# Vision transformer layer with patch embedding, attention and capacity-limited expert routing

A Trainium2 kernel in raw Bass, and a series of changes to it. Each change is traced through the code, then its result is given.

The kernel embeds and normalises the image patches in groups, runs attention image by image with `run_images`, then scatters one record per token into `records`, sorted by expert. A planning phase on `dve`, with sums on `pe`, searches for each expert's capacity limit and builds the tables `rowt`, `expt` and `tct`. `run_tiles` then takes 106 tiles of 128 records through the expert's two matrix products, and `pool` scatters the result rows to `out`. Each engine runs its own program, and named semaphores counted per image or per tile order them. Buffers are indexed by the step's parity `p`, or by `r` of four slots, and a wait on an earlier step's count guards each reuse.

## The inputs

The reference program's inputs, by name, type and shape:

~~~text
x: float32 [64, 3, 224, 224]
cls_tok: float32 [1, 1, 192]
L0_tok_ln_gamma: float32 [3840]
L0_tok_ln_beta: float32 [3840]
L0_tok_W: float32 [3840, 192]
L0_tok_b: float32 [192]
L0_attn_W_qkv: float32 [192, 576]
L0_attn_b_qkv: float32 [576]
L0_attn_W_out: float32 [192, 192]
L0_attn_b_out: float32 [192]
L0_ffn_switch_w: float32 [192, 8]
L0_ffn_switch_b: float32 [8]
L0_ffn_w1: float32 [8, 192, 768]
L0_ffn_b1: float32 [8, 768]
L0_ffn_w2: float32 [8, 768, 192]
L0_ffn_b2: float32 [8, 192]
~~~

## The kernel

This version passes the check below. Parts that the changes do not touch are left out, as marked.

~~~python
from contextlib import ExitStack
import concourse.bass as bass
from concourse import mybir
F32, F16, U32 = mybir.dt.float32, mybir.dt.float16, mybir.dt.uint32
ALU, ACT, AX = mybir.AluOpType, mybir.ActivationFunctionType, mybir.AxisListType
P = 128
IMAGES, SIDE, PATCH, CH = 64, 14, 16, 3
PATCHES = SIDE * SIDE
TOK = PATCHES + 1
REST = PATCHES - P
D, HEADS, HD = 192, 12, 16
TERMS = PATCH * PATCH * CH * 5
KP, KT, SHIFTS = 121, 8, 5
GT = 256
GROUPS = IMAGES * PATCHES // GT
EXPERTS, FF = 8, 768
NTOK = IMAGES * TOK
CAP = int(1.25 * NTOK / EXPERTS)
REC = 196
EPS = 1e-5
NW = 3 * D + D + EXPERTS
W_OUT, W_SW = 3 * D, 4 * D
FAR = float(1 << 22)
TILES = (NTOK + EXPERTS * (P - 1)) // P
REGION = (NTOK // P + 3) * P
DUMMY = EXPERTS * REGION
CHUNK = NTOK // 16
FT = FF // P
STEPS = 29
C_ID, C_TRI, C_COS, C_SIN, C_MULT, C_TOKN, C_VALID, C_FAR, C_SLOT, C_IOTA = 0, 128, 256, 1024, 1792, 1793, 1795, 1797, 1799, 1807
N_CONST = 1816
K_BLOCK, K_BEFORE, K_UPTO, K_IOTA, K_IOTA128, K_SEL, K_TAIL = 0, 128, 256, 384, 512, 640, 648
K_FIRST, K_CODE, K_REGION, K_EXPERT, K_PAD, N_CONST3 = 656, 657, 658, 659, 660, 661
def after(*steps):
    done, total = {}, 0
    for s in steps:
        name, n = s if isinstance(s, tuple) else (s, 1)
        total += n
        done[name] = total
    return done
PLAN = after("onef", "one788", ("prow", 6), "pe_e", "n_cnt", "n_e", "ntile", "dn", "end", "tails", "start", "g_cnt", "tie", "tied",
             "room", "lim", "cut_cnt", "sel_a", "vrow", "sel", ("vals", 3), "cut", "vals_all", ("tables", 3))
SUMS = after("n", "end", "tail", "g", "before", "cut", "table")
class Sems:
    def __init__(self, nc, ctx):
        self._made, self._nc, self._ctx = {}, nc, ctx
    def __getitem__(self, name):
        if name not in self._made:
            self._made[name] = self._ctx.enter_context(self._nc.semaphore(name))
        return self._made[name]
def wait(eng, sem, value):
    if not (isinstance(value, int) and value <= 0):
        eng.wait_ge(sem, value)
def build(nc, xt, wraw, graw, braw, tokb, cls, wqkv, bqkv, wout, bout, wsw, bsw, w1, b1, w2, b2, consts, consts3, out):
    ctx = ExitStack()
    with ctx:
        sb = lambda name, shape, dt=F32: area.enter_context(nc.sbuf_tensor(name, shape, dt))
        area = ctx
        S = Sems(nc, ctx)
        hp = nc.dram_tensor("hp", (IMAGES * PATCHES, D), F32).ap()
# ... lines 61 to 65 left out
        ps = ctx.enter_context(nc.psum_tensor("ps", [P, 8, 512], F32))
# ... lines 67 to 121 left out
        records = nc.dram_tensor("records", (DUMMY + P, REC), F32).ap()
        pflat = nc.dram_tensor("pflat", (2, IMAGES, TOK), F32).ap()
# ... lines 124 to 158 left out
        hl = sb("hl", [P, 2, FF], F16)
        small = sb("small", [P, 2, 8])
        keepp = sb("keepp", [P, 4, 2])
        base = sb("base", [P, 4, D])
        orow = sb("orow", [P, 2, D])
        block = ctx.enter_context(nc.Block())
        def run_images(eng, step):
            for s in range(3):
                step(s, s % 2, s // 2)
            with eng.Fori(0, (IMAGES - 4) // 2) as i:
                step(2 * i + 3, 1, i + 1)
                step(2 * i + 4, 0, i + 2)
            for s in range(IMAGES - 1, IMAGES + 1):
                step(s, s % 2, s // 2)
        def carried(eng):
            eng.sem_inc(S["carried"], 1)
        def front(s):
            return not isinstance(s, int) or s < IMAGES
        def back(s):
            return not isinstance(s, int) or s > 0
        def groups(eng, body):
            for g in range(3):
                body(g, g % 2, g // 2)
            with eng.Fori(0, (GROUPS - 3) // 2) as i:
                body(2 * i + 3, 1, i + 1)
                body(2 * i + 4, 0, i + 2)
        @block.sync
        def _(sp):
            sp.dma_start(wr[:, :, :, :], wraw).then_inc(S["w_in"], 16)
            sp.dma_start(gb[:, 0, :, :], graw).then_inc(S["g_in"], 16)
            sp.dma_start(gb[:, 1, :, :], braw).then_inc(S["b_in"], 16)
            sp.dma_start(cst[:, :], consts).then_inc(S["c_in"], 16)
            sp.dma_start(brow0[:, :], tokb.partition_broadcast(P)).then_inc(S["tb_in"], 16)
            def load(g, p, half):
                wait(sp, S["acc"], 2 * (g - 1))
                wait(sp, S["sq"], g - 1)
                sp.dma_start(xb[:, p, :, :], xt[bass.ds(g, 1), :, :, :].rearrange("g p k t -> (g p) k t")).then_inc(S[f"x_in{p}"], 16)
            groups(sp, load)
            sp.wait_ge(S["wz"], 1)
            for c, n, w, b in ((0, 3 * D, wqkv, bqkv), (W_OUT, D, wout, bout), (W_SW, EXPERTS, wsw, bsw)):
# ... lines 199 to 201 left out
                for r in (64, 96):
                    sp.dma_start(wstage[r:r + 1, 2, c:c + n], b.rearrange("(a n) -> a n", a=1)).then_inc(S["ws_in"], 16)
            sp.wait_ge(S["mem"], 1)
            for q in range(2):
                sp.dma_start(hx[REST:REST + 1, q, 1, :], cls).then_inc(S["cls_in"], 16)
            sp.wait_ge(S["hp_out0"], 16 * ((GROUPS + 1) // 2))
            sp.wait_ge(S["hp_out1"], 16 * (GROUPS // 2))
            def image_in(s, p, half):
                if front(s):
                    wait(sp, S["h2"], s - 1)
                    sp.dma_start(hx[:, p, 0, :], hp[bass.ds(PATCHES * s, P), :]).then_inc(S[f"h_in{p}"], 16)
                    sp.dma_start(hx[0:REST, p, 1, :], hp[bass.ds(PATCHES * s + P, REST), :]).then_inc(S[f"h_in{p}"], 16)
            run_images(sp, image_in)
        @block.gpsimd
        def _(pool):
            pool.memset(mhalf[:, :], -0.5).then_inc(S["mhalf"], 1)
            pool.wait_ge(S["mhalf"], 1)
            def power(g, p, half):
                pool.wait_ge(S["var"], g + 1)
                pool.tensor_tensor(xst[:, p, 3, :], xst[:, p, 2, :], mhalf[:, :], ALU.pow).then_inc(S["rstd"], 1)
# ... lines 222 to 227 left out
            pool.memset(va[:, :, :, :, HD:HD + 1].rearrange("p a t h r -> p (a t) h r"), 1.0).then_inc(S["one"], 1)
            pool.memset(ctxt[:, :, :], 1.0).then_inc(S["one"], 1)
            pool.memset(oneh[:, :], 1.0).then_inc(S["one"], 1)
            pool.wait_ge(S["c_in"], 16)
            pool.tensor_copy(tokn[:, :], cst[:, C_TOKN:C_TOKN + 2]).then_inc(S["one"], 1)
            pool.wait_ge(S["one"], 8)
            pool.drain().then_inc(S["mem"], 1)
            groups(pool, power)
            pool.wait_ge(S["wst"], 6)
            def step(s, p, half):
                k, kp, kh = s - 1, 1 - p, (half if p else half - 1)
                if front(s):
                    pool.wait_ge(S["ln1_var"], s + 1)
                    pool.tensor_tensor(rstd1[:, :], mve[:, 0, :], mhalf[:, :], ALU.pow).then_inc(S["ln1_rstd"], 1)
                    wait(pool, S["q2_ps"], 2 * (s - 1))
                    carried(pool)
                    pool.memset(qks[:, p, :, 0:HEADS, 3, 0:2], 0.0).then_inc(S["m_zero"], 1)
                    for t in range(2):
                        pool.wait_ge(S["qk_hi"], 2 * s + t + 1)
                        src = qk[:, t, :].rearrange("p (w h r) -> p w h r", w=2, r=HD)
                        both = qks[:, p, t, :, :, :].rearrange("p (w h) s r -> p w (h s r)", w=2)
                        hi = qks[:, p, t, :, 0, :].rearrange("p (w h) r -> p w h r", w=2)
                        for w in range(2):
                            pool.tensor_tensor(qks[:, p, t, HEADS * w:HEADS * (w + 1), 1 + w, :], src[:, w, :, :], hi[:, w, :, :],
                                               ALU.subtract).then_inc(S["qk_lo"], 1)
                if back(s):
                    wait(pool, S[f"sc_done{kp}"], 32 * kh)
                    carried(pool)
                    pool.tensor_copy(rec[:, kp, :, REC - 1].bitcast(U32), tokn[:, :]).then_inc(S["tok"], 1)
                    pool.wait_ge(S["tok"], 2 * k + 1)
                    carried(pool)
                    pool.tensor_scalar(tokn[:, :], tokn[:, :], float(TOK), None, ALU.add).then_inc(S["tok"], 1)
                    pool.wait_ge(S["ln2_var"], s)
                    pool.tensor_tensor(rec[:, kp, :, D + 1], mve[:, 1, :], mhalf[:, :], ALU.pow).then_inc(S["ln2_rstd"], 1)
                    pool.tensor_copy(rec[:, kp, :, D], mv[:, 1, :, 0]).then_inc(S["rec_m"], 1)
                    pool.wait_ge(S["prob"], s)
                    carried(pool)
                    pool.tensor_copy(pall[:, 0, :, bass.ds(k, 1)], rec[:, kp, :, D + 2:D + 3]).then_inc(S["pall"], 1)
                    pool.wait_ge(S["onehot"], s)
                    carried(pool)
                    pool.tensor_copy(pall[:, 1, :, bass.ds(k, 1)], code[:, 1, :].unsqueeze(2)).then_inc(S["pall"], 1)
                    wait(pool, S["prefix"], k)
                    pool.tensor_tensor(cum[:, kp, 1, :], cum[:, kp, 0, :], oh[:, kp, 0, :], ALU.add).then_inc(S["cum"], 1)
                    pool.wait_ge(S["cum"], 2 * k + 1)
                    pool.tensor_tensor(cum[:, 1 - kp, 0, :], cum[:, kp, 1, :], oh[:, kp, 1, :], ALU.add).then_inc(S["cum"], 1)
                    pool.wait_ge(S["slot"], s)
                    pool.wait_ge(S["tok"], 2 * k + 1)
                    pool.wait_ge(S["rec_m"], s)
                    pool.wait_ge(S["ln2_rstd"], s)
                    carried(pool)
                    for t in range(2):
                        pool.indirect_dma_start(records, bass.IndirectOffsetOnAxis(ap=idx[:, kp, t:t + 1], axis=0), rec[:, kp, t, :],
                                                None, bounds_check=EXPERTS * REGION - 1, oob_is_err=False).then_inc(S[f"sc_done{kp}"], 16)
            run_images(pool, step)
        @block.scalar
        def _(act):
            def store(g, p, half):
                act.wait_ge(S["ho"], 2 * (g + 1))
                act.dma_start(hp[bass.ds(GT * g, GT), :].rearrange("(t p) d -> p t d", p=P), ho[:, p, :, :]).then_inc(S[f"hp_out{p}"], 16)
            def square(g, p, half):
                act.wait_ge(S[f"x_in{p}"], 16 * (half + 1))
                wait(act, S["sqs"], g)
                act.activation(xsq[:, :, :], xb[:, p, :, :], ACT.Square).then_inc(S["sq"], 1)
                if not (isinstance(g, int) and g == 0):
                    store(g - 1, 1 - p, None)
            groups(act, square)
            store(GROUPS - 1, (GROUPS - 1) % 2, None)
            act.wait_ge(S["mem"], 1)
            def high(name, src):
                act.activation(st[name][:, :, 0, 0:D], src[:, :, :], ACT.Copy).then_inc(S[name + "_hi"], 1)
                act.activation(st[name][:, :, 1, D:256], src[:, :, P:D], ACT.Copy).then_inc(S[name + "_hi"], 1)
            def turned(name, half):
                act.activation(tt[name][:, :, 0:TOK], half[:, :, 0:TOK], ACT.Copy).then_inc(S[name + "_cp"], 1)
# ... lines 301 to 303 left out
                def exps(u):
                    act.wait_ge(S["st_ps"], 6 * k + u + 1)
                    wait(act, S["ctx_ps"], 3 * (k - 1) + u // 2 + 1)
                    g, kt = u // 2, u % 2
                    act.activation(pt[:, kt, 4 * g:4 * g + 4, :].rearrange("p (a c) n -> p a (c n)", a=2),
                                   ps[:, 2:4, 0:2 * TOK], ACT.Exp, scale=HD ** -0.5).then_inc(S["exp"], 1)
                def context(g):
                    act.wait_ge(S["ctx_ps"], 3 * k + g + 1)
                    wait(act, S["ct_ps"], 2 * k)
                    act.activation(ctxt[:, g, 0:TOK], ps[:, 5, 0:TOK], ACT.Copy).then_inc(S["ctx_cp"], 1)
                def keys(u):
                    act.wait_ge(S["k_ps"], 2 * s + u + 1)
                    wait(act, S["st_ps"], 6 * (s - 1))
                    act.activation(kms[0:64, p, 3 * u:3 * u + 3, 0, 0:TOK], half6[0:64, 0:3, 0:TOK], ACT.Copy).then_inc(S["k_cpa"], 1)
# ... lines 318 to 372 left out
        def _(pe):
# ... lines 374 to 397 left out
            groups(pe, product)
            pe.wait_ge(S["mem"], 1)
            pe.wait_ge(S["wst"], 9)
            pe.wait_ge(S["ho"], 2 * GROUPS)
            def turn(name, half):
                a = st[name]
                for t in range(2):
                    for c, src in enumerate((a[:, t, 0, 0:P], a[:, t, 1, 0:P], a[:, t, 1, P:256], a[:, t, 0, P:256])):
                        last = pe.transpose(half[:, c, t * P:(t + 1) * P], src, idh[:, :])
                return last
            def stacked(o, x, t, c, n):
                for i, (a, w) in enumerate(((0, 0), (0, 1), (1, 0), (2, 2), (3, 3))):
                    last = pe.matmul(o, tt[x][:, a, t * P:(t + 1) * P], wst[:, w, c:c + n], start=(i == 0), stop=(i == 4))
                return last
            def pairs(s, p, w, u, half):
                for i in range(3):
                    h = HEADS * w + 2 * (3 * u + i)
                    for t in range(2):
                        last = pe.transpose(half[:, i, t * P:(t + 1) * P], qks[:, p, t, h:h + 2, :, :].rearrange("p h s r -> p (h s r)"), idh[:, :])
                return last
# ... lines 418 to 420 left out
                def queries2(u):
                    pe.wait_ge(S["m_lo"], s)
                    if u == 0:
                        wait(pe, S["t3_cp"], k)
                    else:
                        pe.wait_ge(S["q2_cp"], 2 * k + 1)
                    pairs(k, kp, 0, u, half7).then_inc(S["q2_ps"], 1)
# ... lines 428 to 448 left out
                def project(t):
                    pe.wait_ge(S["t1_cp"], s + 1)
                    wait(pe, S["rope_b"], 2 * s + t)
                    stacked(ps[:, 4, 0:2 * D], "t1", t, 0, 2 * D).then_inc(S["qk_ps"], 1)
# ... lines 453 to 550 left out
        def _(dve):
# ... lines 552 to 554 left out
            for k in range(KT):
# ... lines 556 to 558 left out
                dve.wait_ge(S["wg"], k + 1)
                dve.tensor_reduce(wf[:, k, 0:D], wg[:, k % 2, :, :].rearrange("p s d -> p d s"), AX.X, ALU.add).then_inc(S["wf"], 1)
            dve.wait_ge(S["c_in"], 16)
            dve.tensor_copy(wf[:, :, D], cst[0:KP, C_MULT:C_MULT + 1].broadcast_to([KP, KT])).then_inc(S["ones"], 1)
            dve.wait_ge(S["bw"], 1)
            dve.wait_ge(S["tb_in"], 16)
            dve.tensor_tensor(brow[:, :], ps[:, 6, 0:D], brow0[:, :], ALU.add).then_inc(S["rows"], 1)
            dve.wait_ge(S["gs"], 1)
            dve.tensor_copy(gsum[:, :], ps[:, 7, 0:D]).then_inc(S["rows"], 1)
            dve.wait_ge(S["rows"], 2)
            def sums(g, p, half):
                dve.wait_ge(S["sq"], g + 1)
                wait(dve, S["acc"], 2 * g)
                dve.tensor_reduce(xss[:, :], xsq[:, :, :].rearrange("p k t -> p t k"), AX.X, ALU.add).then_inc(S["sqs"], 1)
            def finish(g, p, half):
                acc = ps[:, 2 * p:2 * p + 2, :]
                dve.wait_ge(S["acc"], 2 * (g + 1))
                dve.tensor_scalar(xst[:, p, 0, :], acc[:, :, D], -1.0 / TERMS, None, ALU.mult).then_inc(S["stat"], 1)
                dve.tensor_scalar(xst[:, p, 1, :], acc[:, :, D + 1], 1.0 / TERMS, None, ALU.mult).then_inc(S["stat"], 1)
                dve.wait_ge(S["stat"], 3 * g + 2)
                dve.tensor_tensor(xst[:, p, 2, :], xst[:, p, 0, :], xst[:, p, 0, :], ALU.mult).then_inc(S["stat"], 1)
                dve.wait_ge(S["stat"], 3 * g + 3)
                dve.scalar_tensor_tensor(out=xst[:, p, 2, :], in0=xst[:, p, 1, :], scalar=EPS, in1=xst[:, p, 2, :],
                                         op0=ALU.add, op1=ALU.subtract).then_inc(S["var"], 1)
                for t in range(2):
                    dve.scalar_tensor_tensor(out=hm[:, t, :], in0=gsum[:, :], scalar=xst[:, p, 0, t:t + 1], in1=acc[:, t, 0:D],
                                             op0=ALU.mult, op1=ALU.add).then_inc(S["hm"], 1)
                dve.wait_ge(S["rstd"], g + 1)
                wait(dve, S[f"hp_out{p}"], 16 * half)
                for t in range(2):
                    dve.wait_ge(S["hm"], 2 * g + t + 1)
                    dve.scalar_tensor_tensor(out=ho[:, p, t, :], in0=hm[:, t, :], scalar=xst[:, p, 3, t:t + 1], in1=brow[:, :],
                                             op0=ALU.mult, op1=ALU.add).then_inc(S["ho"], 1)
            def step(g, p, half):
                sums(g, p, half)
                if not (isinstance(g, int) and g == 0):
                    finish(g - 1, 1 - p, half - 1 if p == 0 else half)
            groups(dve, step)
            finish(GROUPS - 1, 0, GROUPS // 2)
            dve.memset(wstage[:, 2, :], 0.0).then_inc(S["wz"], 1)
            dve.tensor_copy(idh[:, :], ident).then_inc(S["wst"], 1)
# ... lines 600 to 607 left out
            dve.tensor_tensor(wst[96:P, 3, :], wstage[96:P, 2, :], wst[96:P, 3, :], ALU.subtract).then_inc(S["wst"], 1)
            dve.wait_ge(S["mem"], 1)
            dve.wait_ge(S["cls_in"], 32)
            dve.wait_ge(S["wst"], 8)
            dve.tensor_copy(code[:, 0, :], cst[:, C_VALID:C_VALID + 2]).then_inc(S["wst"], 1)
            def low(name, src):
                dve.tensor_tensor(st[name][:, :, 1, 0:D], src[:, :, :], st[name][:, :, 0, 0:D], ALU.subtract).then_inc(S[name + "_lo"], 1)
            def stats(x, i, n, name):
                for t in range(2):
                    dve.bn_stats(mvs[:, i, t, :], x(t)).then_inc(S[name + "_st"], 1)
                dve.wait_ge(S[name + "_st"], 2 * n)
                carried(dve)
                for t in range(2):
                    dve.bn_aggr(mv[:, i, t, :], mvs[:, i, t, :]).then_inc(S[name + "_mv"], 1)
                dve.wait_ge(S[name + "_mv"], 2 * n)
                dve.tensor_scalar(mve[:, i, :], mv[:, i, :, 1], EPS, None, ALU.add).then_inc(S[name + "_var"], 1)
            def step(s, p, half):
                k, kp, kh = s - 1, 1 - p, (half if p else half - 1)
                f, b = front(s), back(s)
                def queries(u, second):
                    n, sem, dst = (k, "q2", q2t) if second else (s, "q", qt)
                    dve.wait_ge(S[sem + "_ps"], 2 * n + u + 1)
                    wait(dve, S["st_ps" if second else "s_ps"], 6 * n)
                    dve.tensor_copy(dst[:, 3 * u:3 * u + 3, 0:TOK], (half7 if second else half6)[:, 0:3, 0:TOK]).then_inc(S[sem + "_cp"], 1)
                def largest(u):
                    q, g = u // 3, u % 3
                    dve.wait_ge(S["s_ps"], 6 * s + u + 1)
                    dve.tensor_reduce(mx[:, q, 4 * g:4 * g + 4].rearrange("p (a b) -> p a b", a=2),
                                      ps[:, 0:2, 0:2 * TOK].rearrange("p a (b n) -> p a b n", b=2), AX.X, ALU.max).then_inc(S["s_max"], 1)
# ... lines 637 to 650 left out
                if f:
                    for t in range(2):
# ... lines 653 to 660 left out
                        wait(dve, S["qk_hi2"], 4 * s)
                        dve.tensor_tensor(qk[:, t, :], ra[:, t, :], rb[:, t, :], ALU.add).then_inc(S["rope"], 1)
                    for u in range(2):
                        dve.wait_ge(S["k_ps"], 2 * s + u + 1)
# ... lines 665 to 668 left out
                for u in range(6):
# ... lines 670 to 682 left out
                    if b and u == 4:
                        dve.wait_ge(S["wo_ps"], s)
                        wait(dve, S[f"sc_done{kp}"], 32 * kh)
                        dve.tensor_tensor(rec[:, kp, :, 0:D], ps[:, 5, 0:2 * D].rearrange("p (t d) -> p t d", t=2), hx[:, kp, :, :], ALU.add).then_inc(S["h2"], 1)
                        dve.wait_ge(S["h2"], s)
                        wait(dve, S["rec_m"], k)
# ... lines 689 to 698 left out
                if f:
                    dve.wait_ge(S["s_max"], 6 * (s + 1))
                    dve.wait_ge(S["q_ps"], 2 * (s + 1))
                    dve.tensor_scalar(qks[:, p, :, 0:HEADS, 3, 0], mx[:, :, :], -1.0, None, ALU.mult).then_inc(S["m_hi"], 1)
                    dve.wait_ge(S["m_hi"], s + 1)
                    dve.scalar_tensor_tensor(out=qks[:, p, :, 0:HEADS, 3, 1], in0=mx[:, :, :], scalar=-1.0, in1=qks[:, p, :, 0:HEADS, 3, 0],
                                             op0=ALU.mult, op1=ALU.subtract).then_inc(S["m_lo"], 1)
                if b:
# ... lines 707 to 713 left out
                    dve.wait_ge(S["ld"], s)
                    dve.scalar_tensor_tensor(out=c8[:, :, :], in0=ld[:, :, :], scalar=0.0, in1=iota, op0=ALU.is_equal, op1=ALU.mult).then_inc(S["c8"], 1)
                    dve.wait_ge(S["c8"], s)
                    dve.tensor_reduce(lsum[:, :], c8[:, :, :], AX.X, ALU.max).then_inc(S["cm"], 1)
# ... lines 718 to 721 left out
                    wait(dve, S["cum"], 2 * (k - 1))
                    dve.tensor_tensor(oh[:, kp, :, :], iota, code[:, 1, :].unsqueeze(2).broadcast_to([P, 2, EXPERTS]), ALU.is_equal).then_inc(S["onehot"], 1)
                    dve.wait_ge(S["le"], s)
                    dve.tensor_reduce(lmx[:, :], le[:, :, :], AX.X, ALU.add).then_inc(S["lsum"], 1)
                    dve.wait_ge(S["lsum"], s)
                    dve.reciprocal(rec[:, kp, :, D + 2], lmx[:, :]).then_inc(S["prob"], 1)
                    dve.wait_ge(S["prefix"], s)
                    dve.tensor_tensor(sl[:, :, :], ps[:, 5, 256:256 + 2 * EXPERTS].rearrange("p (t e) -> p t e", t=2),
                                      cst[:, C_SLOT:C_SLOT + EXPERTS].unsqueeze(1).broadcast_to([P, 2, EXPERTS]), ALU.add).then_inc(S["slot_a"], 1)
                    dve.wait_ge(S["slot_a"], s)
                    dve.tensor_tensor(sl2[:, :, :], sl[:, :, :], oh[:, kp, :, :], ALU.mult).then_inc(S["slot_b"], 1)
                    dve.wait_ge(S["slot_b"], s)
                    dve.tensor_reduce(slot[:, :], sl2[:, :, :], AX.X, ALU.add).then_inc(S["slot_c"], 1)
                    dve.wait_ge(S["slot_c"], s)
                    dve.tensor_tensor(idx[:, kp, :], slot[:, :], cst[:, C_FAR:C_FAR + 2], ALU.add).then_inc(S["slot"], 1)
            run_images(dve, step)
        def early_done(eng):
            eng.wait_ge(S["early"], 4)
        def run_tiles(eng, step):
            for s in range(8):
                step(s, s % 2, s % 4, s // 4)
            whole = (TILES - 8) // 4
            with eng.Fori(0, whole) as i:
                for r in range(4):
                    step(4 * i + (8 + r), r % 2, r, i + 2)
            for s in range(8 + 4 * whole, TILES + 3):
                step(s, s % 2, s % 4, s // 4)
        def within(s, back):
            return not isinstance(s, int) or 0 <= s - back < TILES
# ... lines 751 to 783 left out
            def step(s, p, r, q):
                if within(s, 0):
                    row = sp.value_load(rowt[0:1, bass.ds(s, 1)], min_val=0, max_val=DUMMY)
                    wait(sp, S[f"y_out{r}"], 16 * q)
                    sp.dma_start(xr[:, r, :], records[bass.ds(row, P), :]).then_inc(S[f"x4_in{r}"], 16)
# ... lines 789 to 792 left out
        def _(pool):
# ... lines 794 to 827 left out
            for e in range(EXPERTS):
                pool.indirect_dma_start(records, bass.IndirectOffsetOnAxis(ap=tails[:, e:e + 1], axis=0), padrec[:, :],
                                        None, bounds_check=DUMMY - 1, oob_is_err=False).then_inc(S["tail_out"], 16)
            pool.wait_ge(S["tail_out"], 16 * EXPERTS)
            for e in range(1, EXPERTS):
                lows(e)
            pool.wait_ge(S["plan"], PLAN["tables"])
            def step(s, p, r, q):
                if within(s, 0):
                    x, v = xr[:, r, :], small[:, p, :]
                    prob, n = x[:, D + 2:D + 3], bass.ds(s, 1)
                    col = lambda i: v[:, i:i + 1]
                    pool.wait_ge(S[f"x4_in{r}"], 16 * (q + 1))
                    carried(pool)
                    pool.tensor_copy(small[:, p, 4:6], tct[:, :, n].rearrange("p a n -> p (a n)")).then_inc(S["kept"], 1)
                    pool.tensor_copy(col(0), x[:, REC - 1:REC].bitcast(U32)).then_inc(S["kept"], 1)
                    pool.wait_ge(S["kept"], 7 * s + 1)
                    carried(pool)
                    pool.tensor_scalar(col(1), col(4), prob, None, ALU.is_equal).then_inc(S["kept"], 1)
                    pool.wait_ge(S["kept"], 7 * s + 2)
                    pool.wait_ge(S["kept"], 7 * s + 3)
                    carried(pool)
                    pool.tensor_scalar(col(2), col(5), col(0), col(1), ALU.is_ge, ALU.mult).then_inc(S["kept"], 1)
                    pool.wait_ge(S["kept"], 7 * s + 4)
                    carried(pool)
                    pool.tensor_scalar(col(3), col(4), prob, col(2), ALU.is_lt, ALU.add).then_inc(S["kept"], 1)
                    pool.wait_ge(S["kept"], 7 * s + 5)
                    wait(pool, S["fin"], s - 3)
                    pool.tensor_tensor(keepp[:, r, 0:1], col(3), prob, ALU.mult).then_inc(S["kept"], 1)
                    pool.wait_ge(S["kept"], 7 * s + 6)
                    pool.tensor_tensor(keepp[:, r, 1:2], prob, keepp[:, r, 0:1], ALU.subtract).then_inc(S["kept"], 1)
                if within(s, 3):
                    o = (r + 1) % 4
                    pool.wait_ge(S["fin"], s - 2)
                    carried(pool)
                    pool.indirect_dma_start(out, bass.IndirectOffsetOnAxis(ap=xr[:, o, REC - 1:REC].bitcast(U32), axis=0), orow[:, 1 - p, :],
                                            None, bounds_check=NTOK - 1, oob_is_err=False).then_inc(S[f"y_out{o}"], 16)
            run_tiles(pool, step)
        @block.scalar
        def _(act):
            act.drain().then_inc(S["early"], 1)
            early_done(act)
            act.wait_ge(S["b2_in"], 32)
            act.activation(b2s[:, :, :], fb2[:, :, :], ACT.Copy).then_inc(S["b2_hi"], 1)
# ... lines 872 to 880 left out
            def step(s, p, r, q):
                def gelu(half):
                    act.wait_ge(S["h_ps"], 2 * s - 1 + half)
                    wait(act, S["hl"], 2 * (s - 3) + 2)
                    act.activation(hf[:, 1 - p, 3 * P * half:3 * P * (half + 1)], ps[:, 2 + 2 * (1 - p) + half, 0:3 * P], ACT.Gelu).then_inc(S["hf"], 1)
                def high(half):
                    act.wait_ge(S["hf"], 2 * s - 1 + half)
                    wait(act, S["y_ps"], s - 2)
                    act.activation(hh[:, 1 - p, 3 * P * half:3 * P * (half + 1)], hf[:, 1 - p, 3 * P * half:3 * P * (half + 1)], ACT.Copy).then_inc(S["hh"], 1)
                if within(s, 1):
                    gelu(0)
                if within(s, 0):
                    act.wait_ge(S["xn4"], s + 1)
                    wait(act, S["t4_ps"], s - 1)
                    act.activation(st4[:, p, 0, 0:D], xn4[:, p, :], ACT.Copy).then_inc(S["x_hi"], 1)
                    act.activation(st4[:, p, 1, D:256], xn4[:, p, P:D], ACT.Copy).then_inc(S["x_hi"], 1)
                if within(s, 1):
                    high(0)
                    gelu(1)
                    high(1)
                if within(s, 0):
                    act.wait_ge(S["t4_ps"], s + 1)
                    wait(act, S["h_ps"], 2 * (s - 1))
                    act.activation(xt4[:, p, :, :], ps[:, p, 0:256].bitcast(F16).rearrange("p (c n) -> p c n", c=4), ACT.Copy).then_inc(S["xt4"], 1)
# ... lines 905 to 938 left out
            def step(s, p, r, q):
                if within(s, 1):
                    e = pe.value_load(expt[0:1, bass.ds(s - 1, 1)], min_val=0, max_val=EXPERTS - 1)
                    pe.wait_ge(S["xt4"], s)
                    wait(pe, S["hf"], 2 * (s - 3) + 2)
                    for f in range(FT):
                        for i, (a, w) in enumerate(((0, 0), (0, 1), (1, 0), (2, 2), (3, 3))):
                            last = pe.matmul(ps[:, 2 + 2 * (1 - p) + f // 3, (f % 3) * P:(f % 3 + 1) * P],
                                             w1s[:, bass.ds(e, 1), w * FF + f * P:w * FF + (f + 1) * P], xt4[:, 1 - p, a, :],
                                             start=(i == 0), stop=(i == 4))
                        if f % 3 == 2:
                            last.then_inc(S["h_ps"], 1)
                if within(s, 0):
                    pe.wait_ge(S["x_lo"], s + 1)
                    pe.wait_ge(S["x_hi"], 2 * (s + 1))
                    wait(pe, S["xt4"], s - 1)
                    o = ps[:, p, 0:256].bitcast(F16)
                    for c, src in enumerate((st4[:, p, 0, 0:P], st4[:, p, 1, 0:P], st4[:, p, 1, P:256], st4[:, p, 0, P:256])):
                        last = pe.transpose(o[:, c * P:(c + 1) * P], src, idh[:, :])
                    last.then_inc(S["t4_ps"], 1)
                if within(s, 2):
                    e = pe.value_load(expt[0:1, bass.ds(s - 2, 1)], min_val=0, max_val=EXPERTS - 1)
                    pe.wait_ge(S["hh"], 2 * (s - 1))
                    pe.wait_ge(S["hl"], 2 * (s - 1))
                    wait(pe, S["fin"], s - 3)
                    y = ps[:, 6 + p, 0:D]
                    pe.matmul(y, oneh[:, :], b2s[:, bass.ds(e, 1), :], start=True, stop=False)
                    for f in range(FT):
                        for i, (a, w) in enumerate(((hh, 0), (hh, 1), (hl, 0))):
                            last = pe.matmul(y, a[:, p, f * P:(f + 1) * P], w2s[:, bass.ds(e, 1), (2 * f + w) * D:(2 * f + w + 1) * D],
                                             start=False, stop=(f == FT - 1 and i == 2))
                    last.then_inc(S["y_ps"], 1)
            run_tiles(pe, step)
        @block.vector
        def _(dve):
# ... lines 974 to 984 left out
            C = {n: c[:, :] for n, c in cols.items()}
# ... lines 986 to 989 left out
            dve.scalar_tensor_tensor(out=pe_e[:, :], in0=eb[:, 1, :], scalar=c3[:, K_CODE:K_CODE + 1], in1=eb[:, 0, :],
                                     op0=ALU.is_equal, op1=ALU.mult).then_inc(S["plan"], 1)
            dve.wait_ge(S["plan"], PLAN["pe_e"])
            def count(src, bound, op, acc, name, n=CHUNK):
                dve.tensor_scalar(scr[:, 0:n], src, bound, None, op, ALU.add, accum_out=C[acc]).then_inc(S[name], 1)
            count(pe_e[:, :], 0.0, ALU.is_gt, "cnt", "plan")
            dve.wait_ge(S["sums"], SUMS["n"])
# ... lines 997 to 999 left out
            count(iota128, C["n_e"], ALU.is_lt, "ntile", "plan", P)
            dve.tensor_scalar(dn[:, :], c3[:, K_SEL:K_SEL + EXPERTS], C["n_e"], None, ALU.mult).then_inc(S["plan"], 1)
            dve.wait_ge(S["sums"], SUMS["end"])
            dve.wait_ge(S["plan"], PLAN["ntile"])
            dve.tensor_copy(C["end"], ps[:, 3, 1:2]).then_inc(S["plan"], 1)
            dve.wait_ge(S["sums"], SUMS["tail"])
            dve.tensor_tensor(tails[:, :], ps[:, 4, 0:EXPERTS], c3[:, K_TAIL:K_TAIL + EXPERTS], ALU.add).then_inc(S["plan"], 1)
            dve.wait_ge(S["plan"], PLAN["end"])
            dve.tensor_tensor(C["start"], C["end"], C["ntile"], ALU.subtract).then_inc(S["plan"], 1)
            with dve.Fori(0, STEPS) as i:
                dve.wait_ge(S["cand"], i + 1)
                dve.wait_ge(S["halved"], i + 1)
                count(pe_e[:, :], C["cand"], ALU.is_ge, "cnt", "count")
                dve.wait_ge(S["sum_ps"], i + 1)
                dve.scalar_tensor_tensor(out=C["took"], in0=ps[:, 2, 0:1], scalar=float(CAP), in1=C["stepc"], op0=ALU.is_ge, op1=ALU.mult).then_inc(S["took"], 1)
                dve.wait_ge(S["took"], i + 1)
                dve.tensor_scalar(C["stepc"], C["stepc"], 0.5, None, ALU.mult).then_inc(S["halved"], 1)
                dve.wait_ge(S["lo"], i + 1)
                dve.tensor_tensor(C["lo"], C["took"], C["lo"], ALU.add).then_inc(S["lo"], 1)
                dve.wait_ge(S["lo"], i + 2)
                dve.wait_ge(S["halved"], i + 2)
                dve.tensor_tensor(C["cand"], C["lo"], C["stepc"], ALU.add).then_inc(S["cand"], 1)
            dve.wait_ge(S["count"], STEPS)
            count(pe_e[:, :], C["lo"], ALU.is_gt, "cnt", "plan")
            dve.tensor_scalar(tie[:, :], pe_e[:, :], C["lo"], None, ALU.is_equal).then_inc(S["plan"], 1)
            dve.wait_ge(S["plan"], PLAN["tie"])
            dve.wait_ge(S["plan"], PLAN["one788"])
            dve.tensor_tensor_scan(tied[:, :], one788[:, :], tie[:, :], 0.0, ALU.mult, ALU.add).then_inc(S["plan"], 1)
            dve.wait_ge(S["sums"], SUMS["g"])
            dve.tensor_scalar(C["room"], ps[:, 3, 2:3], -1.0, float(CAP), ALU.mult, ALU.add).then_inc(S["plan"], 1)
            dve.wait_ge(S["sums"], SUMS["before"])
            dve.wait_ge(S["plan"], PLAN["room"])
            dve.tensor_tensor(C["lim"], C["room"], ps[:, 4, 8:9], ALU.subtract).then_inc(S["plan"], 1)
            dve.wait_ge(S["plan"], PLAN["lim"])
            dve.wait_ge(S["plan"], PLAN["tied"])
            dve.wait_ge(S["plan"], PLAN["g_cnt"])
            count(tied[:, :], C["lim"], ALU.is_lt, "cutc", "plan")
            dve.wait_ge(S["plan"], PLAN["start"])
            dve.tensor_scalar(ended[:, :], iota, C["end"], first, ALU.is_lt, ALU.mult).then_inc(S["plan"], 1)
            dve.scalar_tensor_tensor(out=C["vrow"], in0=C["start"], scalar=-float(P), in1=c3[:, K_REGION:K_REGION + 1],
                                     op0=ALU.mult, op1=ALU.add).then_inc(S["plan"], 1)
            dve.wait_ge(S["plan"], PLAN["sel_a"])
            dve.scalar_tensor_tensor(out=sel[:, :], in0=iota, scalar=C["start"], in1=ended[:, :], op0=ALU.is_ge, op1=ALU.mult).then_inc(S["plan"], 1)
            dve.wait_ge(S["plan"], PLAN["sel"])
            dve.wait_ge(S["plan"], PLAN["vrow"])
            dve.scalar_tensor_tensor(out=vals[:, 0, :], in0=iota128[:, 0:TILES], scalar=C["vrow"], in1=sel[:, 0:TILES],
                                     op0=ALU.add, op1=ALU.mult).then_inc(S["plan"], 1)
            dve.tensor_scalar(vals[:, 1, :], sel[:, 0:TILES], c3[:, K_EXPERT:K_EXPERT + 1], None, ALU.mult).then_inc(S["plan"], 1)
            dve.tensor_scalar(vals[:, 2, :], sel[:, 0:TILES], C["lo"], None, ALU.mult).then_inc(S["plan"], 1)
            dve.wait_ge(S["sums"], SUMS["cut"])
            dve.wait_ge(S["plan"], PLAN["cut_cnt"])
            dve.tensor_copy(C["cutc"], ps[:, 3, 3:4]).then_inc(S["plan"], 1)
            dve.wait_ge(S["plan"], PLAN["cut"])
            dve.tensor_scalar(vals[:, 3, :], sel[:, 0:TILES], C["cutc"], None, ALU.mult).then_inc(S["plan"], 1)
            dve.wait_ge(S["sums"], SUMS["table"])
            table = ps[:, 5, 0:4 * TILES].rearrange("p (a n) -> p a n", a=4)
            dve.tensor_scalar(rowt[:, :], table[:, 0, :], float(DUMMY), None, ALU.add).then_inc(S["plan"], 1)
            dve.tensor_copy(expt[:, :], table[:, 1, :]).then_inc(S["plan"], 1)
            dve.tensor_copy(tct[:, :, :], table[:, 2:4, :]).then_inc(S["plan"], 1)
            dve.wait_ge(S["st4"], 1)
            def step(s, p, r, q):
                if within(s, 0):
                    x = xr[:, r, :]
                    dve.wait_ge(S[f"x4_in{r}"], 16 * (q + 1))
                    wait(dve, S["x_hi"], 2 * (s - 1))
                    wait(dve, S["x_lo"], s - 1)
                    wait(dve, S["base"], s - 1)
                    dve.tensor_scalar(xn4[:, p, :], x[:, 0:D], x[:, D:D + 1], x[:, D + 1:D + 2], ALU.subtract, ALU.mult).then_inc(S["xn4"], 1)
                if within(s, 3):
                    o = (r + 1) % 4
                    dve.wait_ge(S["y_ps"], s - 2)
                    dve.wait_ge(S["kept"], 7 * (s - 3) + 6)
                    dve.wait_ge(S["base"], s - 2)
                    if not isinstance(s, int) or s >= 5:
                        dve.wait_ge(S[f"y_out{(r + 3) % 4}"], 16 * (q if r else q - 1))
                    dve.scalar_tensor_tensor(out=orow[:, 1 - p, :], in0=ps[:, 6 + 1 - p, 0:D], scalar=keepp[:, o, 0:1], in1=base[:, o, :],
                                             op0=ALU.mult, op1=ALU.add).then_inc(S["fin"], 1)
                if within(s, 0):
                    dve.wait_ge(S["x_hi"], 2 * s + 1)
                    dve.wait_ge(S["xn4"], s + 1)
                    wait(dve, S["t4_ps"], s - 1)
                    dve.tensor_tensor(st4[:, p, 1, 0:D], xn4[:, p, :], st4[:, p, 0, 0:D], ALU.subtract).then_inc(S["x_lo"], 1)
                    dve.wait_ge(S["kept"], 7 * s + 7)
                    wait(dve, S["fin"], s - 3)
                    dve.scalar_tensor_tensor(out=base[:, r, :], in0=xn4[:, p, :], scalar=keepp[:, r, 1:2], in1=x[:, 0:D],
                                             op0=ALU.mult, op1=ALU.add).then_inc(S["base"], 1)
                if within(s, 1):
                    for half in range(2):
                        dve.wait_ge(S["hh"], 2 * s - 1 + half)
                        wait(dve, S["y_ps"], s - 2)
                        c = slice(3 * P * half, 3 * P * (half + 1))
                        dve.tensor_tensor(hl[:, 1 - p, c], hf[:, 1 - p, c], hh[:, 1 - p, c], ALU.subtract).then_inc(S["hl"], 1)
            run_tiles(dve, step)
def constants3():
    import numpy as np
    c = np.zeros((P, N_CONST3), np.float32)
    e, k = np.arange(P) // 16, np.arange(P) % 16
    same = e[:, None] == e[None]
    c[:, K_BLOCK:K_BLOCK + P] = same
    c[:, K_BEFORE:K_BEFORE + P] = same & (k[:, None] < k[None])
    c[:, K_UPTO:K_UPTO + P] = (k[:, None] == 0) & (e[:, None] <= e[None])
    c[:, K_IOTA:K_IOTA + P] = np.arange(P)
    c[:, K_IOTA128:K_IOTA128 + P] = P * np.arange(P)
    c[:, K_SEL:K_SEL + EXPERTS] = (k[:, None] == 0) & (e[:, None] == np.arange(EXPERTS))
    c[:, K_TAIL:K_TAIL + EXPERTS] = np.arange(EXPERTS) * REGION + np.arange(P)[:, None]
    c[:, K_FIRST] = k == 0
# ... lines 1106 to 1110 left out
_OTHERS = ("L0_tok_b", "cls_tok", "L0_attn_W_qkv", "L0_attn_b_qkv", "L0_attn_W_out", "L0_attn_b_out", "L0_ffn_switch_w",
           "L0_ffn_switch_b", "L0_ffn_w1", "L0_ffn_b1", "L0_ffn_w2", "L0_ffn_b2")
def kernel(x, cls_tok, L0_tok_ln_gamma, L0_tok_ln_beta, L0_tok_W, **others):
# ... lines 1114 to 1124 left out
    for name, a in given.items():
        arrays[f"in_{name}_dram"] = a
        args.append(nc.dram_tensor(f"in_{name}_dram", a.shape, mybir.dt.from_np(a.dtype), kind="ExternalInput").ap())
    args.append(nc.dram_tensor("out_0_dram", (NTOK, D), F32, kind="ExternalOutput").ap())
# ... lines 1129 to 1165 left out
def constants(mult):
# ... lines 1167 to 1175 left out
    sign = np.tile(np.array([-1.0, 1.0], np.float32), HD // 2)
    for t in range(2):
        c[:, C_COS + t * 2 * D:C_COS + (t + 1) * 2 * D] = np.tile(np.cos(emb[place[t]]), (1, 2 * HEADS))
        c[:, C_SIN + t * 2 * D:C_SIN + (t + 1) * 2 * D] = np.tile(np.sin(emb[place[t]]) * sign, (1, 2 * HEADS))
# ... lines 1180 to 1188 left out
~~~

## The check

Each version is built for the chip and then run in the instruction-level simulator with its race detector on. The run must end, and the outputs must be finite and agree with the reference within bounds. A version can fail by a data race (a PSUM bank conflict among them), a semaphore race, a deadlock, NaN or inf, wrong values, a read of memory that it has not written, or a refusal by the build. The simulator fills memory that was never written with NaN and refuses most reads of bytes that still belong to an earlier tile.

## Change 1, to the kernel above

~~~diff
--- before.py
+++ after.py
@@ -1068,7 +1068,7 @@
                 if within(s, 3):
                     o = (r + 1) % 4
                     dve.wait_ge(S["y_ps"], s - 2)
-                    dve.wait_ge(S["kept"], 7 * (s - 3) + 6)
+                    dve.wait_ge(S["kept"], 6 * (s - 3) + 5)
                     dve.wait_ge(S["base"], s - 2)
                     if not isinstance(s, int) or s >= 5:
                         dve.wait_ge(S[f"y_out{(r + 3) % 4}"], 16 * (q if r else q - 1))
@@ -1079,7 +1079,7 @@
                     dve.wait_ge(S["xn4"], s + 1)
                     wait(dve, S["t4_ps"], s - 1)
                     dve.tensor_tensor(st4[:, p, 1, 0:D], xn4[:, p, :], st4[:, p, 0, 0:D], ALU.subtract).then_inc(S["x_lo"], 1)
-                    dve.wait_ge(S["kept"], 7 * s + 7)
+                    dve.wait_ge(S["kept"], 6 * s + 6)
                     wait(dve, S["fin"], s - 3)
                     dve.scalar_tensor_tensor(out=base[:, r, :], in0=xn4[:, p, :], scalar=keepp[:, r, 1:2], in1=x[:, 0:D],
                                              op0=ALU.mult, op1=ALU.add).then_inc(S["base"], 1)
~~~

The two waits of `dve` on `S["kept"]` in the tile `step` now count six increments a tile where they counted seven. Two things are to be checked: whether `6 * (s - 3) + 5` is reached only after `pool` has written the `keepp[:, o, 0:1]` that `orow` uses, and whether `6 * s + 6` is reached only after `keepp[:, r, 1:2]` of tile `s` is written.

`pool` raises `S["kept"]` seven times a tile: two copies, `col(1)`, `col(2)`, `col(3)`, then `keepp[:, r, 0:1]` sixth and `keepp[:, r, 1:2]` seventh. For `orow`, `6 * (s - 3) + 5` names too low a count from the start. At step 3 it asks for 5, the increment of `col(3)`, although `dve` has by then already waited for 18 at step 2. That cover is `6 * s` against the `7 * s - 15` needed. It runs out at step 16, with 96 against 97, but from step 5 on `dve` also waits here for the scatter of tile `s - 5`, which `pool` issues in step `s - 2` behind its own wait for `7 * (s - 2) + 6`, so this read stays ordered.

The other place is met first, at tile 0. There `6 * s + 6` is 6, the increment of `keepp[:, 0, 0:1]`. On `pool`, the subtraction that writes `keepp[:, 0, 1:2]` itself waits for `7 * s + 6`, also 6, and only its completion brings 7.

The sixth increment therefore releases both the write on `pool` and the read on `dve` that computes `base`. `wait(dve, S["fin"], s - 3)` is skipped at `s` = 0. Nothing orders the read against the write: a data race on `keepp`.

Verdict: it fails with a data race.

Result: the version failed with a data race.

~~~text
RaceCondition: Single-core race (core 0)
WRITE(keepp) without proper synchronization with prior op READ(keepp) which is DVE instruction #4111, but this WRITE is only synchronized with DVE instructions through #4108.
Prior Instruction I-9492 : DVE TensorScalarPtr wait:S[kept]>=6 out=[dt.float32@base_set:[[768, 128], [1, 192]]] in=[dt.float32@xn4_set:[[384, 128], [1, 192]], dt.float32@keepp_set+1:[[8, 128], [1, 1]], dt.float32@xr_set:[[784, 128], [1, 192]]] op0=AluOpType.mult reverse0=False op1=AluOpType.add reverse1=False apply_transpose=False is_tensor_scalar_addr=False is_scalar_tensor_tensor=True is_tensor_tensor_scan=False negate_second_output=False  update:S[base]++1
[cut]
~~~

## Change 2, to the kernel above

~~~diff
--- before.py
+++ after.py
@@ -838,28 +838,21 @@
                     prob, n = x[:, D + 2:D + 3], bass.ds(s, 1)
                     col = lambda i: v[:, i:i + 1]
                     pool.wait_ge(S[f"x4_in{r}"], 16 * (q + 1))
-                    carried(pool)
-                    pool.tensor_copy(small[:, p, 4:6], tct[:, :, n].rearrange("p a n -> p (a n)")).then_inc(S["kept"], 1)
                     pool.tensor_copy(col(0), x[:, REC - 1:REC].bitcast(U32)).then_inc(S["kept"], 1)
-                    pool.wait_ge(S["kept"], 7 * s + 1)
-                    carried(pool)
-                    pool.tensor_scalar(col(1), col(4), prob, None, ALU.is_equal).then_inc(S["kept"], 1)
-                    pool.wait_ge(S["kept"], 7 * s + 2)
-                    pool.wait_ge(S["kept"], 7 * s + 3)
-                    carried(pool)
-                    pool.tensor_scalar(col(2), col(5), col(0), col(1), ALU.is_ge, ALU.mult).then_inc(S["kept"], 1)
-                    pool.wait_ge(S["kept"], 7 * s + 4)
-                    carried(pool)
-                    pool.tensor_scalar(col(3), col(4), prob, col(2), ALU.is_lt, ALU.add).then_inc(S["kept"], 1)
-                    pool.wait_ge(S["kept"], 7 * s + 5)
+                    pool.tensor_scalar(col(1), tct[:, 0, n], prob, None, ALU.is_equal).then_inc(S["kept"], 1)
+                    pool.wait_ge(S["kept"], 6 * s + 1)
+                    pool.wait_ge(S["kept"], 6 * s + 2)
+                    pool.tensor_scalar(col(2), tct[:, 1, n], col(0), col(1), ALU.is_ge, ALU.mult).then_inc(S["kept"], 1)
+                    pool.wait_ge(S["kept"], 6 * s + 3)
+                    pool.tensor_scalar(col(3), tct[:, 0, n], prob, col(2), ALU.is_lt, ALU.add).then_inc(S["kept"], 1)
+                    pool.wait_ge(S["kept"], 6 * s + 4)
                     wait(pool, S["fin"], s - 3)
                     pool.tensor_tensor(keepp[:, r, 0:1], col(3), prob, ALU.mult).then_inc(S["kept"], 1)
-                    pool.wait_ge(S["kept"], 7 * s + 6)
+                    pool.wait_ge(S["kept"], 6 * s + 5)
                     pool.tensor_tensor(keepp[:, r, 1:2], prob, keepp[:, r, 0:1], ALU.subtract).then_inc(S["kept"], 1)
                 if within(s, 3):
                     o = (r + 1) % 4
                     pool.wait_ge(S["fin"], s - 2)
-                    carried(pool)
                     pool.indirect_dma_start(out, bass.IndirectOffsetOnAxis(ap=xr[:, o, REC - 1:REC].bitcast(U32), axis=0), orow[:, 1 - p, :],
                                             None, bounds_check=NTOK - 1, oob_is_err=False).then_inc(S[f"y_out{o}"], 16)
             run_tiles(pool, step)
~~~

The tile `step` on `pool` reads `tct` directly instead of copying it into `small`, drops its `carried` calls, and increments and waits on `S["kept"]` at six a tile. Two things are to be checked: whether the instructions reading `tct` at `n` can follow their waits directly, and whether the values of `S["kept"]` that `dve` waits for match the increments `pool` makes.

`dve` writes `tct` as the last of the three `tables` increments, and `PLAN["tables"]` is 33, the sum of the whole plan. `pool` waits for that before its tile loop, and `x` is held by `S[f"x4_in{r}"]`. The direct reads at `n` are ordered, and `pool`'s own waits, `6 * s + 1` to `6 * s + 5`, fit its six increments.

`dve` still waits for `7 * s + 7` before `base`. After tile t, `pool` has given `6 * (t + 1)`. At step 5 `dve` needs 42, which tile 6 supplies. At step 6 `dve` first writes `orow`, bringing `S["fin"]` to 4, and then needs 49.

`pool` scatters in step 6 with `S["fin"]` at 4 and computes tile 7, whose `keepp` write also needs 4. `S["kept"]` is then 48. The scatter of step 7 waits for `S["fin"]` at `s - 2`, which is 5. The fifth increment is in `dve`'s step 7, behind its wait for 49. The 49th increment is tile 8's copy into `col(0)`, behind `pool`'s wait for 5. Neither engine can move: a deadlock.

Verdict: it deadlocks.

Result: the version deadlocked.

~~~text
DeadlockException: Deadlock detected!
simulate(): machine quiescent with 5 timeline(s) still parked — deadlock:
  Core 0: PL waits for DVE, DVE waits for PL.
  The program has branches, so an instruction said to be still to come may never run.
  Core 0: PL is stuck at I-4403 (RegisterMove, just before kernel.py:856): fin (Sem235) is 4 and must be >= 5. DVE I-9535 (TensorScalarPtr, kernel.py:1068) would add 1, but comes 11 instructions after I-9518, where DVE is stuck; 9 more instructions would add to it.
  Core 0: DVE is stuck at I-9518 (EventSemaphore, just before kernel.py:1077): kept (Sem234) is 48 and must be >= 49. PL I-4415 (TensorCopy, kernel.py:841) would add 1, but comes 5 instructions after I-4403, where PL is stuck; 35 more instructions would add to it.
[cut]
~~~

## Change 3, to the kernel above

~~~diff
--- before.py
+++ after.py
@@ -240,7 +240,6 @@
                     pool.wait_ge(S["ln1_var"], s + 1)
                     pool.tensor_tensor(rstd1[:, :], mve[:, 0, :], mhalf[:, :], ALU.pow).then_inc(S["ln1_rstd"], 1)
                     wait(pool, S["q2_ps"], 2 * (s - 1))
-                    carried(pool)
                     pool.memset(qks[:, p, :, 0:HEADS, 3, 0:2], 0.0).then_inc(S["m_zero"], 1)
                     for t in range(2):
                         pool.wait_ge(S["qk_hi"], 2 * s + t + 1)
@@ -252,10 +251,8 @@
                                                ALU.subtract).then_inc(S["qk_lo"], 1)
                 if back(s):
                     wait(pool, S[f"sc_done{kp}"], 32 * kh)
-                    carried(pool)
                     pool.tensor_copy(rec[:, kp, :, REC - 1].bitcast(U32), tokn[:, :]).then_inc(S["tok"], 1)
                     pool.wait_ge(S["tok"], 2 * k + 1)
-                    carried(pool)
                     pool.tensor_scalar(tokn[:, :], tokn[:, :], float(TOK), None, ALU.add).then_inc(S["tok"], 1)
                     pool.wait_ge(S["ln2_var"], s)
                     pool.tensor_tensor(rec[:, kp, :, D + 1], mve[:, 1, :], mhalf[:, :], ALU.pow).then_inc(S["ln2_rstd"], 1)
~~~

Three calls of `carried` on `pool` in the image `step` are removed: before the `memset` of `qks`, the copy of `tokn` into `rec`, and the addition to `tokn`. Two things are to be checked: whether the waits on `S["q2_ps"]` and `S["sc_done{kp}"]` still hold the `memset` and the copy, and whether the copy has read `tokn` before the addition overwrites it.

`wait(pool, S["q2_ps"], 2 * (s - 1))` still stands directly before the `memset`. `queries2` increments `S["q2_ps"]` once for each of its two `u`, after `pairs` has read `qks[:, kp]`. The value thus covers images 0 to `s - 2`, including the last user of slot `p`. `wait(pool, S[f"sc_done{kp}"], 32 * kh)` still stands before the copy into `rec`. Each image scatters twice at 16, and `kh` earlier images used slot `kp`, so 32 times `kh` means every earlier scatter from it has landed. `carried` compared no value; it added 1 to its own semaphore. Both waits hold their instruction.

`S["tok"]` rises twice an image: the copy brings it to `2 * k + 1` and the addition to `2 * k + 2`. The line `pool.wait_ge(S["tok"], 2 * k + 1)` stays between them. The Trainium skill's "GPSIMD Engine Reference" states that an instruction completes when reads and writes are done on all eight cores, and that this gates a waiter on its semaphore. The copy has therefore read all of `tokn` before the addition overwrites it.

Verdict: it passes the check.

Result: the version passed the check.

## Change 4, to the kernel above

~~~diff
--- before.py
+++ after.py
@@ -1035,11 +1035,11 @@
             dve.wait_ge(S["plan"], PLAN["g_cnt"])
             count(tied[:, :], C["lim"], ALU.is_lt, "cutc", "plan")
             dve.wait_ge(S["plan"], PLAN["start"])
-            dve.tensor_scalar(ended[:, :], iota, C["end"], first, ALU.is_lt, ALU.mult).then_inc(S["plan"], 1)
+            dve.tensor_scalar(scr[:, 0:P], iota, C["end"], first, ALU.is_lt, ALU.mult).then_inc(S["plan"], 1)
             dve.scalar_tensor_tensor(out=C["vrow"], in0=C["start"], scalar=-float(P), in1=c3[:, K_REGION:K_REGION + 1],
                                      op0=ALU.mult, op1=ALU.add).then_inc(S["plan"], 1)
             dve.wait_ge(S["plan"], PLAN["sel_a"])
-            dve.scalar_tensor_tensor(out=sel[:, :], in0=iota, scalar=C["start"], in1=ended[:, :], op0=ALU.is_ge, op1=ALU.mult).then_inc(S["plan"], 1)
+            dve.scalar_tensor_tensor(out=sel[:, :], in0=iota, scalar=C["start"], in1=scr[:, 0:P], op0=ALU.is_ge, op1=ALU.mult).then_inc(S["plan"], 1)
             dve.wait_ge(S["plan"], PLAN["sel"])
             dve.wait_ge(S["plan"], PLAN["vrow"])
             dve.scalar_tensor_tensor(out=vals[:, 0, :], in0=iota128[:, 0:TILES], scalar=C["vrow"], in1=sel[:, 0:TILES],
~~~

The intermediate mask that `sel` is computed from is written to and read from `scr[:, 0:P]` instead of `ended`. Two things are to be checked: whether the write of the mask is ordered after the `count` over `tied`, which also writes `scr`, and whether the read for `sel` comes after that mask is complete and before anything else writes `scr`.

`count` passes `scr[:, 0:n]` as its elementwise output, with `n=CHUNK`, which is 12608 // 16 = 788. The call over `tied` therefore writes columns 0 to 787, and its completion is the plan's increment `cut_cnt`, number 22. The mask now goes to `scr[:, 0:P]`, columns 0 to 127 of the same buffer. The line between the two is `dve.wait_ge(S["plan"], PLAN["start"])`, which asks for 16. `dve` had already waited for `PLAN["lim"]`, 21, before the count, so this wait is satisfied without it.

Being next in the program does not close that gap: the Trainium skill's "VectorE: DVE Perf Modes" says that the pipeline flush between two operations is not a data-visibility fence and that unheld operations start earlier. The mask's write is thus not ordered after the count's write of the same 128 columns: a data race on `scr`.

The read for `sel` waits for `PLAN["sel_a"]`, 23, the number of the mask's own increment, and the `sel` and `vals` instructions behind it write other buffers. That place does not mend the unordered pair of writes.

Verdict: it fails with a data race.

Result: the version failed with a data race.

~~~text
RaceCondition: Single-core race (core 0)
WRITE(scr) without proper synchronization with prior op WRITE(scr) which is DVE instruction #4097, but this WRITE is only synchronized with DVE instructions through #4096.
Prior Instruction I-9465 : DVE TensorScalarPtr wait:S[plan]>=17 out=[dt.float32@scr_set:[[788, 128], [1, 788]], dt.float32@cutc_set:[[1, 128], [1, 1]]] in=[dt.float32@tied_set:[[788, 128], [1, 788]], dt.float32@lim_set:[[1, 128], [1, 1]]] op0=AluOpType.is_lt reverse0=False op1=AluOpType.add reverse1=False apply_transpose=False is_tensor_scalar_addr=False is_scalar_tensor_tensor=False is_tensor_tensor_scan=False negate_second_output=False  update:S[plan]++1
[cut]
~~~
